# A change to a kernel

A Trainium2 kernel in raw Bass. Each change is traced through the code before it is run; then its result is given, and at the end why.

## The inputs

From the reference program:

~~~python
kernel_name = 'mk_prb_d1_jaxref_r8_63418c'
_drawn_inputs = setup_inputs
def setup_inputs(seed: int=0):
    np.random.seed(seed)
    _w = jnp.asarray
    def _L0_attn_setup():
        import jax, jax.numpy as jnp
        import numpy as np
        import math
        D_MODEL = 128
        NUM_HEADS = 16
        THETA = 10000.0
        def _rope(x, theta):
            n, d_k = (x.shape[-2], x.shape[-1])
            powers = jnp.arange(0, d_k, 2, dtype=jnp.float32) / d_k
            freqs = 1.0 / theta ** powers
            t = jnp.arange(n, dtype=jnp.float32)
            angles = jnp.outer(t, freqs)
            cos = jnp.cos(angles).astype(x.dtype)
            sin = jnp.sin(angles).astype(x.dtype)
            x_even = x[..., 0::2]
            x_odd = x[..., 1::2]
            rot_even = x_even * cos - x_odd * sin
            rot_odd = x_even * sin + x_odd * cos
            return jnp.stack([rot_even, rot_odd], axis=-1).reshape(x.shape)
        key = jax.random.key(seed)
        ks = jax.random.split(key, 5)
        B, N, D = (2, 256, D_MODEL)
        std = math.sqrt(2.0 / (D + D))
        x = jax.random.normal(ks[0], (B, N, D), dtype=jnp.float32)
        wq = jax.random.normal(ks[1], (D, D), dtype=jnp.float32) * std
        wk = jax.random.normal(ks[2], (D, D), dtype=jnp.float32) * std
        wv = jax.random.normal(ks[3], (D, D), dtype=jnp.float32) * std
        wo = jax.random.normal(ks[4], (D, D), dtype=jnp.float32) * std
        return {'x': x, 'wq': wq, 'wk': wk, 'wv': wv, 'wo': wo}
    _L0_attn_in = _L0_attn_setup()
    def _L0_ffn_setup():
        import jax, jax.numpy as jnp
        import numpy as np
        B, S, K, N = (8, 1024, 128, 128)
        key = jax.random.key(seed)
        k1, k2, k3, k4 = jax.random.split(key, 4)
        x = jax.random.normal(k1, (B, S, K), dtype=jnp.float32)
        CB = jnp.clip(jnp.round(jax.random.normal(k2, (N, K), dtype=jnp.float32) * 42.0), -127.0, 127.0)
        SCB = jax.random.uniform(k3, (N,), dtype=jnp.float32, minval=0.5, maxval=2.0)
        bias = jax.random.normal(k4, (N,), dtype=jnp.float32) * 0.02
        return {'x': x, 'CB': CB, 'SCB': SCB, 'bias': bias}
    _L0_ffn_in = _L0_ffn_setup()
    _d = {'L0_attn_x': _L0_attn_in['x'], 'L0_attn_wq': _L0_attn_in['wq'], 'L0_attn_wk': _L0_attn_in['wk'], 'L0_attn_wv': _L0_attn_in['wv'], 'L0_attn_wo': _L0_attn_in['wo'], 'L0_ffn_CB': _L0_ffn_in['CB'], 'L0_ffn_SCB': _L0_ffn_in['SCB'], 'L0_ffn_bias': _L0_ffn_in['bias']}
    _x0 = _d['L0_attn_x']
    _d['L0_attn_x'] = jax.random.normal(jax.random.fold_in(jax.random.key(seed), 1), (2, 1024, 128), dtype=_x0.dtype)
    del _x0
    return _d
def setup_inputs(seed=0):
    import zlib
    import numpy as np
    out = dict(_drawn_inputs(seed))
    spreads = {}
    factors = {'L0_attn_wq': 2.761, 'L0_attn_wk': 2.711, 'L0_ffn_bias': 8.0}
    for name, (base, spread) in spreads.items():
        noise = np.random.default_rng([zlib.crc32(name.encode()), seed]).standard_normal(out[name].shape)
        drawn = base * np.exp(spread * noise) if base else spread * noise
        out[name] = jnp.asarray(drawn.astype(out[name].dtype))
    for name, factor in factors.items():
        out[name] = (out[name] * factor).astype(out[name].dtype)
    return out
~~~

## The kernel

This version passes the check below. Parts that the changes do not touch are left out, as marked.

~~~python
from contextlib import ExitStack
import numpy as np
import concourse.bass as bass
from concourse import mybir
P = 128
BATCH, SEQ, DM = 2, 1024, 128
HEADS, DH = 16, 8
TILES = BATCH * SEQ // P
TPB = SEQ // P
HALF = 512
QUAD = 4
QUADS = BATCH * HEADS // QUAD
SLOTS = 3
PARTS = 3
GROUP = PARTS * DH
STACK = PARTS * GROUP
SHIFT = STACK
NSHIFT = 2
SCALE = float(1.0 / np.sqrt(np.float32(DH)))
EPS = 1e-5
LOWEST = -3.0e38
TWO_ONES = float(np.frombuffer(np.array([0x3F803F80], np.uint32).tobytes(), np.float32)[0])
F32 = mybir.dt.float32
BF16 = mybir.dt.bfloat16
ALU = mybir.AluOpType
ACT = mybir.ActivationFunctionType
FULL, D0, D1, D2 = range(4)
STEPS = [(D0, 0, 0), (D1, 0, None), (D2, 0, None)]
STEPS += [(FULL, 1, kb) for kb in range(4)]
STEPS += [(D0, 1, 4), (D1, 1, None), (D2, 1, None)]
NSTEPS = len(STEPS)
BANKS = [2 if kind == D2 else 4 for kind, _, _ in STEPS]
BANK_END = [sum(BANKS[:s + 1]) for s in range(NSTEPS)]
NBANKS = sum(BANKS)
MASKS = [{FULL: 0, D0: 1, D1: 2, D2: 1}[kind] for kind, _, _ in STEPS]
MASK_END = [sum(MASKS[:s + 1]) for s in range(NSTEPS)]
NMASKS = sum(MASKS)
LAST = {0: 2, 1: 9}
FIRST = {0: 0, 1: 3}
LAG = 2
B_RING = 3
P_RING = 5
UNITS = []
# ... lines 44 to 46 left out
NUNITS = len(UNITS)
HALF_UNITS = sum(t < TPB // 2 for t, _ in UNITS)
def units_after():
    blocks = [(t + 1) * len(heads) for t, heads in UNITS]
    out, u, work = [], 0, 0
    for n in range(NBANKS):
        k = 0
        while u < NUNITS and work + blocks[u] / 2 <= sum(blocks) * (n + 1) / NBANKS:
            work += blocks[u]
            u += 1
            k += 1
        out.append(k)
    out[-1] += NUNITS - u
    return out
def unit_place(u, j):
    t, heads = UNITS[u]
    w = (t + 1) * P
    pitch = HALF if len(heads) == 2 else 256 if t == 1 else w
    return (j - heads[0]) * pitch, w
GROUPS = TILES // 2
EARLY = {2: 0, 8: 1, 14: 2, 20: 3, 26: 4, 31: 5}
TURN_BACK, PROJECT = 2, 4
def attention_ffn_kernel(nc, x, weights, rope, scb, bias, out):
    ctx = ExitStack()
    with ctx:
        def sb(name, shape, dt):
            return ctx.enter_context(nc.sbuf_tensor(name, shape, dt))
        def sem(name):
            return ctx.enter_context(nc.semaphore(name))
        x_sb = sb("x_sb", [P, TILES, DM], F32)
        xn = sb("xn", [P, TILES, DM], F32)
        xnT = sb("xnT", [P, TILES * P], F32)
        w_sb = sb("w_sb", [P, 7, DM], F32)
        rope_sb = sb("rope_sb", [P, 2, SEQ], F32)
        scb_sb = sb("scb_sb", [P, DM], F32)
        bias_sb = sb("bias_sb", [P, DM], F32)
# ... lines 83 to 90 left out
        rot = sb("rot", [P, 2, HALF], F32)
        rest = sb("rest", [P, 2, HALF], F32)
        v_all = sb("v_all", [P, TILES, DM], F32)
        va = sb("va", [P, TPB, QUAD, 32], F32)
        qs = sb("qs", [P, SLOTS, 2, QUAD, HALF], BF16)
        ks = sb("ks", [P, SLOTS, 2, QUAD, HALF], BF16)
# ... lines 97 to 101 left out
        ot = sb("ot", [P, QUADS, SEQ], F32)
        rden = sb("rden", [P, 2, 2 * HEADS], F32)
        on = sb("on", [P, 2, 2 * DM], F32)
        onT = sb("onT", [P, 2, 2 * DM], F32)
        parts = ot[:, QUADS // 2:, :].rearrange("p a b -> p (a b)").bitcast(BF16)\
            .rearrange("p (r n t) -> p r n t", r=2, t=HALF)
        def part(c, n):
            return parts[:, (c // 2) % 2, 5 * (c % 2) + n, :]
        masked_scores = prod[:, :, :, :].rearrange("p u m q -> p u (m q)")
        y_sb = xn
        psA = ctx.enter_context(nc.psum_tensor("psA", [P, 4 * HALF], F32))
        psB = ctx.enter_context(nc.psum_tensor("psB", [P, B_RING * HALF], F32))
        psV = ctx.enter_context(nc.psum_tensor("psV", [P, HALF], F32))
        scratch = nc.dram_tensor("scratch", [4, HEADS, DH, PARTS, BATCH * SEQ], BF16)
        def bank_a(n):
            return psA[:, n * HALF:(n + 1) * HALF]
        def bank_b(n):
            return psB[:, n * HALF:(n + 1) * HALF]
        def round_bank(r, w):
            if r % 2:
                return bank_a(w)
            return bank_b(w) if w < 3 else psV[:, :]
        def result_bank(g, n):
            if g < GROUPS - 1:
                return bank_a(n)
            return bank_b(n) if n < 3 else psV[:, :]
        x_in = [sem(f"x_in{g}") for g in range(4)]
        w_in = sem("w_in")
        rope_in = sem("rope_in")
# ... lines 131 to 133 left out
        pads_ready = sem("pads_ready")
        wq_scaled = sem("wq_scaled")
        cb_scaled = sem("cb_scaled")
# ... lines 137 to 139 left out
        xn_ready = sem("xn_ready")
        xn_turned = sem("xn_turned")
        xnT_ready = sem("xnT_ready")
        projected = sem("projected")
        products = sem("products")
        rotated = sem("rotated")
        part1 = sem("part1")
        rest1 = sem("rest1")
        part2 = sem("part2")
        part3 = sem("part3")
        part_again = sem("part_again")
        scratch_out = [sem(f"scratch_out{r}") for r in range(4)]
        v_projected = sem("v_projected")
        v_ready = sem("v_ready")
        xb_ready = sem("xb_ready")
        stack_in = [sem(f"stack_in{h}") for h in range(2)]
        a_filled = sem("a_filled")
        a_drained = sem("a_drained")
        split_step = sem("split_step")
        shift_split = sem("shift_split")
# ... lines 160 to 175 left out
        passed = sem("passed")
        def wait(eng, semaphore, value, alone=False):
            if isinstance(value, int) and value <= 0:
                return
            eng.wait_ge(semaphore, value)
            if alone and not isinstance(value, int):
                eng.sem_inc(passed, 1)
        STACK_DMAS = 7
        SHIFT_DMAS = 4
        ROUND_DMAS = 4
        block = ctx.enter_context(nc.Block())
        @block.sync
        def _(sp):
# ... lines 189 to 191 left out
            def store_parts(r):
                b, hf = divmod(r, 2)
                tok = b * SEQ + hf * HALF
                for w in range(4):
                    c = 2 * r + (w == 3)
                    sp.wait_ge(part3, c + 1)
                    if w < 3:
                        sp.wait_ge(part_again, 2 * r + 2)
                    n = w if w < 3 else 5
                    sp.dma_start(scratch[w, :, :, :, tok:tok + HALF].rearrange("h d p t -> (h d) p t"),
                                 parts[:, r % 2, n:n + PARTS, :]).then_inc(scratch_out[r], 16)
            def load_stack(i, hf):
                slot, heads, tok = i % SLOTS, (i % 4) * QUAD, (i // 4) * SEQ + hf * HALF
                for g in range(PARTS):
                    for w, stack in ((g, qs), (3, ks)):
                        sp.dma_start(stack[g * GROUP:(g + 1) * GROUP, bass.ds(slot, 1), hf, :, :].rearrange("r o h t -> r (o h) t"),
                                     scratch[w, bass.ds(heads, QUAD), :, :, bass.ds(tok, HALF)]
                                     .rearrange("h d p t -> (d p) h t")).then_inc(stack_in[hf], 16)
                sp.dma_start(qs[SHIFT:SHIFT + NSHIFT, bass.ds(slot, 1), hf, :, :].rearrange("r o h t -> r (o h) t"),
                             qs[SHIFT + NSHIFT:SHIFT + 2 * NSHIFT, bass.ds(slot, 1), hf, :, :].rearrange("r o h t -> r (o h) t"))\
                    .then_inc(stack_in[hf], 16)
            def store_shifts(i, hf):
                slot = i % SLOTS
                wait(sp, shift_turned[hf], i + 1, alone=True)
                for blk in range(4):
                    dst = qs[SHIFT:SHIFT + NSHIFT, bass.ds(slot, 1), hf, :, :]
                    dst = dst.rearrange("r o h (t k q) -> r o (h t) k q", k=4, q=32)[:, :, :, blk, :]
                    sp.dma_start(dst, shiftsT[32 * blk:32 * blk + 32, hf, :]).then_inc(shift_in[hf], 16)
            for hf in range(2):
                store_parts(hf)
                sp.wait_ge(scratch_out[hf], 16 * ROUND_DMAS)
                sp.wait_ge(pads_ready, 2)
                load_stack(0, hf)
            sp.wait_ge(pads_ready, 4)
            for hf in range(2):
                sp.wait_ge(stack_in[hf], 16 * STACK_DMAS)
                load_stack(1, hf)
            store_shifts(0, 0)
            for r in range(2, 4):
                store_parts(r)
            for r in range(2, 4):
                sp.wait_ge(scratch_out[r], 16 * ROUND_DMAS)
            sp.wait_ge(pads_ready, 6)
            def body(i):
                store_shifts(i, 1)
                for hf in range(2):
                    wait(sp, stack_in[hf], (i + 2) * (16 * STACK_DMAS), alone=True)
                wait(sp, b_filled, i * NBANKS, alone=True)
                for hf in range(2):
                    load_stack(i + 2, hf)
                store_shifts(i + 1, 0)
            body(0)
            with sp.Fori(1, QUADS - 2) as i:
                body(i)
            store_shifts(6, 1)
            store_shifts(7, 0)
            store_shifts(7, 1)
            ov = out.rearrange("(t p) d -> p t d", p=P)
            for g in range(GROUPS):
                sp.wait_ge(y_ready, g + 1)
                sp.dma_start(ov[:, 2 * g:2 * g + 2, :], y_sb[:, 2 * g:2 * g + 2, :]).then_inc(y_out, 16)
            sp.wait_ge(y_out, 16 * GROUPS)
        @block.gpsimd
        def _(pool):
# ... lines 256 to 259 left out
            pool.memset(exponent[:, :], -0.5).then_inc(rstd_step, 1)
            def pads(slot):
                pool.memset(qs[:, slot, :, :, :].rearrange("p a h t -> p (a h t)").bitcast(F32), 0.0)\
                    .then_inc(pads_ready, 1)
                pool.memset(ks[:, slot, :, :, :].rearrange("p a h t -> p (a h t)").bitcast(F32), TWO_ONES)\
                    .then_inc(pads_ready, 1)
            pads(0)
            for g in range(4):
                bt = slice(4 * g, 4 * g + 4)
                pool.wait_ge(ln_step, 2 * g + 2)
                pool.tensor_scalar(var_eps[:, bt], mv[:, bt, 1], EPS, None, ALU.add).then_inc(rstd_step, 1)
                pool.wait_ge(rstd_step, g + 2)
                pool.tensor_tensor(rstd[:, bt], var_eps[:, bt], exponent[:, bt], ALU.pow).then_inc(rstd_ready, 1)
            pool.memset(cmask[:, :], 0.0).then_inc(cmask_ready, 1)
            pool.wait_ge(cmask_ready, 1)
            pool.affine_select(out=cmask[:, SEQ - P:SEQ], in_=cmask[:, SEQ - P:SEQ], compare_op=ALU.is_ge,
                               fill=LOWEST, base=0, pattern=[[-1, P]], channel_multiplier=1).then_inc(cmask_ready, 1)
            def third_part(c):
                pool.wait_ge(part2, c + 1)
                if c >= 4:
                    pool.wait_ge(scratch_out[c // 2 - 2], 16 * ROUND_DMAS)
                pool.tensor_tensor(part(c, 2), rest[:, c % 2, :], part(c, 1), ALU.subtract).then_inc(part3, 1)
            for c in range(4):
                third_part(c)
            pads(1)
            for c in range(4, 8):
                third_part(c)
            pads(2)
            pool.memset(va[:, :, :, :], 0.0).then_inc(cb_scaled, 1)
            pool.wait_ge(vec_in, 32)
            pool.wait_ge(w_in, 16)
            pool.tensor_scalar(scb_sb[:, :], scb_sb[:, :], 1.0 / 127.0, None, ALU.mult).then_inc(cb_scaled, 1)
            pool.wait_ge(cb_scaled, 2)
            pool.memset(va[:, :, :, DH:DH + 1], 1.0).then_inc(cb_scaled, 1)
            pool.tensor_tensor(w_sb[:, 6, :], w_sb[:, 6, :], scb_sb[:, :], ALU.mult).then_inc(cb_scaled, 1)
            def split_maxima(i, hf):
                n = 2 * i + hf
                wait(pool, a_drained, i * NUNITS + (NUNITS if hf else HALF_UNITS))
                if hf == 0:
                    wait(pool, shift_turned[0], i, alone=True)
                else:
                    wait(pool, shift_turned[1], i, alone=True)
                pool.tensor_scalar(shifts[:, hf, 0:16], mx[:, hf, :], -1.0, None, ALU.mult).then_inc(split_step, 1)
                pool.wait_ge(split_step, 2 * n + 1)
                pool.tensor_tensor(mrest[:, hf, :], mx[:, hf, :], shifts[:, hf, 0:16], ALU.add).then_inc(split_step, 1)
                wait(pool, split_step, 2 * n + 2, alone=True)
                pool.tensor_scalar(shifts[:, hf, 16:32], mrest[:, hf, :], -1.0, None, ALU.mult).then_inc(shift_split, 1)
            def copy_v(i, hf):
                tiles, ch = (i // 4) * TPB + hf * 4, (i % 4) * (QUAD * DH)
                src = v_all[:, bass.ds(tiles, 4), bass.ds(ch, QUAD * DH)].rearrange("p t (h d) -> p t h d", d=DH)
                pool.tensor_copy(va[:, hf * 4:hf * 4 + 4, :, 0:DH], src).then_inc(va_ready, 1)
            def mask(i, s):
                kind = STEPS[s][0]
                buf = ring[:, s % P_RING, :]
                wait(pool, exp_done, i * NBANKS + BANK_END[s], alone=True)
                if kind == D2:
                    views = [buf[:, 0:QUAD * 256].rearrange("p (h q) -> p h q", h=QUAD)[:, :, 0:P]]
                else:
                    blocks = buf.rearrange("p (h k q) -> p h k q", h=QUAD, k=4)
                    views = [blocks[:, :, k, :] for k in ((0,) if kind == D0 else (0, 3))]
                for view in views:
                    pool.affine_select(out=view, in_=view, compare_op=ALU.is_ge, fill=0.0, base=0,
                                       pattern=[[0, QUAD], [1, P]], channel_multiplier=-1).then_inc(masked, 1)
            def body(i, more):
                split_maxima(i, 1)
                wait(pool, pv_done, i * NSTEPS - 3)
                copy_v(i, 0)
                mask(i, 0)
                mask(i, 1)
                wait(pool, pv_done, i * NSTEPS)
                copy_v(i, 1)
                mask(i, 2)
                if more:
                    split_maxima(i + 1, 0)
                mask(i, 7)
                mask(i, 8)
                mask(i, 9)
            split_maxima(0, 0)
            pool.wait_ge(xn_ready, TILES)
            pool.tensor_tensor(x_sb[:, :, :], x_sb[:, :, :], bias_sb[:, :].unsqueeze(1).to_broadcast([P, TILES, DM]),
                               ALU.add).then_inc(xb_ready, 1)
            pool.wait_ge(v_ready, 4)
            body(0, True)
            with pool.Fori(1, QUADS - 1) as i:
                body(i, True)
            body(QUADS - 1, False)
        @block.scalar
        def _(act):
            act.dma_start(w_sb[:, :, :], weights).then_inc(w_in, 16)
            act.dma_start(rope_sb[:, :, :], rope).then_inc(rope_in, 16)
            act.dma_start(scb_sb[:, :], scb.partition_broadcast(P)).then_inc(vec_in, 16)
            act.dma_start(bias_sb[:, :], bias.partition_broadcast(P)).then_inc(vec_in, 16)
            act.wait_ge(w_in, 16)
            act.activation(w_sb[:, 0:2, :], w_sb[:, 0:2, :], ACT.Copy, scale=SCALE).then_inc(wq_scaled, 1)
            for g in range(4):
                act.wait_ge(xn_turned, g + 1)
                act.activation(xnT[:, g * HALF:(g + 1) * HALF], bank_a(g), ACT.Copy).then_inc(xnT_ready, 1)
            def parts_of(c, source, n):
                act.activation(part(c, n), source[:, c % 2, :], ACT.Copy).then_inc((part1, part2)[n], 1)
            def again(c, n):
                if c % 2 == 0:
                    act.activation(part(c, 3 + n), (rot, rest)[n][:, c % 2, :], ACT.Copy).then_inc(part_again, 1)
            for c in range(9):
                if c < 8:
                    act.wait_ge(rotated, c + 1)
                    if c >= 4:
                        act.wait_ge(scratch_out[c // 2 - 2], 16 * ROUND_DMAS)
                    parts_of(c, rot, 0)
                    again(c, 0)
                if c >= 1:
                    act.wait_ge(rest1, c)
                    parts_of(c - 1, rest, 1)
                    again(c - 1, 1)
            for g in range(4):
                act.wait_ge(v_projected, g + 1)
                act.activation(v_all[:, 4 * g:4 * g + 4, :].rearrange("p t d -> p (t d)"), round_bank(4, g),
                               ACT.Copy).then_inc(v_ready, 1)
            def exps(i, s, then=None):
                wait(act, pv_done, i * NSTEPS + s - P_RING + 1)
                for n in range(BANK_END[s] - BANKS[s], BANK_END[s]):
                    k = n - (BANK_END[s] - BANKS[s])
                    wait(act, b_filled, i * NBANKS + n + 1)
                    act.activation(ring[:, s % P_RING, k * HALF:(k + 1) * HALF], bank_b(n % B_RING), ACT.Exp)\
                        .then_inc(exp_done, 1)
                    if then:
                        then(n)
            def save(i, hf):
                wait(act, pv_done, i * NSTEPS + LAST[hf] + 1)
                act.activation(ot[:, bass.ds(i, 1), hf * HALF:(hf + 1) * HALF].rearrange("p o q -> p (o q)"),
                               psV[:, :], ACT.Copy).then_inc(ot_saved, 1)
            def body(i, first):
                for s in range(NSTEPS):
                    exps(i, s)
                    if s == LAG - 1 and not first:
                        save(i - 1, 1)
                    if s == LAST[0] + LAG:
                        save(i, 0)
            def copy_turned(g):
                act.wait_ge(on_turned, g + 1)
                if g >= 2:
                    act.wait_ge(y_filled, g - 1)
                act.activation(onT[:, g % 2, :], result_bank(g, 2)[:, 0:2 * P], ACT.Copy).then_inc(onT_ready, 1)
            body(0, True)
            with act.Fori(1, QUADS - 1) as i:
# ... lines 404 to 415 left out
        def _(dve):
            def statistics(g):
                dve.wait_ge(x_in[g], 16)
                for t in range(4 * g, 4 * g + 4):
                    last = dve.bn_stats(stats[:, t, :], x_sb[:, t, :])
                last.then_inc(ln_step, 1)
                dve.wait_ge(ln_step, 2 * g + 1)
                for t in range(4 * g, 4 * g + 4):
                    last = dve.bn_aggr(mv[:, t, :], stats[:, t, :])
                last.then_inc(ln_step, 1)
            def normalise(g):
                dve.wait_ge(rstd_ready, g + 1)
                for t in range(4 * g, 4 * g + 4):
                    dve.tensor_scalar(xn[:, t, :], x_sb[:, t, :], mv[:, t, 0:1], rstd[:, t:t + 1],
                                      ALU.subtract, ALU.mult).then_inc(xn_ready, 1)
            statistics(0)
            for g in range(4):
                if g < 3:
                    statistics(g + 1)
                normalise(g)
            def leave(c):
                dve.wait_ge(part1, c + 1)
                if c >= 2:
                    dve.wait_ge(part3, c - 1)
                    if c % 2 == 0:
                        dve.wait_ge(part_again, c)
                dve.tensor_tensor(rest[:, c % 2, :], rot[:, c % 2, :], part(c, 0),
                                  ALU.subtract).then_inc(rest1, 1)
            dve.wait_ge(rope_in, 16)
            for c in range(8):
                r, w = divmod(c, 2)
                cols = slice((r % 2) * HALF, (r % 2 + 1) * HALF)
                dve.wait_ge(projected, c + 1)
                for m in range(2):
                    dve.tensor_tensor(prod[:, c % 2, m, :], round_bank(r, 2 * w + m), rope_sb[:, m, cols],
                                      ALU.mult).then_inc(products, 1)
                dve.wait_ge(products, 2 * c + 2)
                if c >= 2 and c % 2 == 0:
                    dve.wait_ge(part_again, c - 1)
                dve.tensor_tensor(rot[:, c % 2, :], prod[:, c % 2, 0, :], prod[:, c % 2, 1, :],
                                  ALU.add).then_inc(rotated, 1)
                if c >= 1:
                    leave(c - 1)
            leave(7)
            def maximum(i, u):
                t, heads = UNITS[u]
                wait(dve, a_filled, i * NUNITS + u + 1, alone=True)
                for j in heads:
                    at, w = unit_place(u, j)
                    col = j * 4 + t % 4
                    last = dve.tensor_tensor_reduce(masked_scores[:, u % 2, at:at + w],
                                                    psA[:, (u % 2) * SEQ + at:(u % 2) * SEQ + at + w],
                                                    cmask[:, SEQ - w:SEQ], 1.0, LOWEST, ALU.add, ALU.max,
                                                    mx[:, t // 4, col:col + 1])
                last.then_inc(a_drained, 1)
            def turn_shifts(i, hf):
                wait(dve, shift_split, 2 * i + hf + 1)
                wait(dve, shift_in[hf], i * (16 * SHIFT_DMAS))
                dve.transpose(shiftsT[:, hf, :], shifts[:, hf, :]).then_inc(shift_turned[hf], 1)
            def body(i, more):
                if not more:
                    turn_shifts(i, 1)
                    return
                for u in range(NUNITS):
                    if u == 1:
                        turn_shifts(i, 1)
                    if u == HALF_UNITS + 2:
                        turn_shifts(i + 1, 0)
                    maximum(i + 1, u)
# ... lines 485 to 487 left out
                    turn_shifts(0, 0)
                maximum(0, u)
            body(0, True)
            with dve.Fori(1, QUADS - 1) as i:
                body(i, True)
            body(QUADS - 1, False)
            dve.wait_ge(xb_ready, 1)
            def normalise_heads(g):
                dve.wait_ge(o_turned, g + 1)
                both = psA[:, 0:SEQ] if g < GROUPS - 1 else psB[:, 0:SEQ]
                heads = both.rearrange("p (h c) -> p h c", c=32)
                if g >= 2:
                    dve.wait_ge(on_turned, g - 1)
                dve.reciprocal(rden[:, g % 2, :], heads[:, :, DH]).then_inc(recip_ready, 1)
                dve.wait_ge(recip_ready, g + 1)
                dve.tensor_tensor(on[:, g % 2, :].rearrange("p (h d) -> p h d", d=DH), heads[:, :, 0:DH],
                                  rden[:, g % 2, :].unsqueeze(2).to_broadcast([P, 2 * HEADS, DH]),
                                  ALU.mult).then_inc(on_ready, 1)
            def result(g):
                dve.wait_ge(y_filled, g + 1)
                dve.tensor_tensor(y_sb[:, 2 * g:2 * g + 2, :].rearrange("p t d -> p (t d)"),
                                  result_bank(g, 3)[:, 0:2 * P],
                                  x_sb[:, 2 * g:2 * g + 2, :].rearrange("p t d -> p (t d)"),
                                  ALU.add).then_inc(y_ready, 1)
            for g in range(GROUPS - 2):
                normalise_heads(g)
# ... lines 514 to 519 left out
        def _(pe):
            pe.wait_ge(ident_ready, 2)
            def turn_rows(g):
                for t in range(4 * g, 4 * g + 4):
                    pe.wait_ge(xn_ready, t + 1)
                    mm = pe.transpose(bank_a(g)[:, (t % 4) * P:(t % 4 + 1) * P], xn[:, t, :], ident[:, :])
                mm.then_inc(xn_turned, 1)
            def project_round(r):
                pe.wait_ge(xnT_ready, 4 if r else 1)
                if r >= 2:
                    pe.wait_ge(products, 8 * (r - 1) - 4)
                for w in range(4):
                    mm = pe.matmul(round_bank(r, w), w_sb[:, w, :], xnT[:, r * HALF:(r + 1) * HALF],
                                   start=True, stop=True)
                    if w % 2:
                        mm.then_inc(projected, 1)
            turn_rows(0)
            pe.wait_ge(wq_scaled, 1)
            project_round(0)
            for g in range(1, 4):
                turn_rows(g)
            for r in range(1, 4):
                project_round(r)
            pe.wait_ge(products, 12)
            for t in range(TILES):
                mm = pe.matmul(round_bank(4, t // 4)[:, (t % 4) * P:(t % 4 + 1) * P], xnT[:, t * P:(t + 1) * P],
                               w_sb[:, 4, :], start=True, stop=True)
                if t % 4 == 3:
                    mm.then_inc(v_projected, 1)
            def stack(tensor, i, j, start, size):
                half, at = divmod(start, HALF)
                return tensor[:, bass.ds(i % SLOTS, 1), half, j, at:at + size].rearrange("p o t -> p (o t)")
            def scores(i, u):
                t, heads = UNITS[u]
                if u in (0, HALF_UNITS):
                    wait(pe, stack_in[u // HALF_UNITS], (i + 1) * (16 * STACK_DMAS))
                wait(pe, a_drained, i * NUNITS + u - 1)
                for j in heads:
                    at, w = unit_place(u, j)
                    for k in range(0, w, HALF):
                        mm = pe.matmul(psA[:, (u % 2) * SEQ + at + k:(u % 2) * SEQ + at + min(k + HALF, w)],
                                       stack(qs, i, j, t * P, P), stack(ks, i, j, k, min(HALF, w - k)),
                                       start=True, stop=True)
                mm.then_inc(a_filled, 1)
            def shifted(i, s, k):
                kind, hf, kb = STEPS[s]
# ... lines 566 to 581 left out
            def values(i, s):
# ... lines 583 to 597 left out
                for b, q0, pitch, at in pieces:
                    for j in range(QUAD):
                        src = ring[:, s % P_RING, j * pitch + at:j * pitch + at + HALF - q0]
                        mm = pe.matmul(psV[32 * j:32 * j + 32, q0:HALF], va[:, b, j, :], src,
                                       start=(s == FIRST[hf]), stop=(s == LAST[hf]))
                mm.then_inc(pv_done, 1)
            after = units_after()
            def body(i, first, more, then=None):
                u = 0
                for s in range(NSTEPS):
                    for k in range(BANKS[s]):
                        n = BANK_END[s] - BANKS[s] + k
                        shifted(i, s, k)
                        if k == 1:
                            if s >= LAG:
                                values(i, s - LAG)
                            elif not first:
                                values(i - 1, NSTEPS + s - LAG)
                        if more:
                            for _ in range(after[n]):
                                scores(i + 1, u)
                                u += 1
                        if then:
                            then(n)
            pe.wait_ge(products, 16)
            for u in range(NUNITS):
                scores(0, u)
            pe.wait_ge(v_ready, 4)
            body(0, True, True)
            with pe.Fori(1, QUADS - 1) as i:
                body(i, False, True)
            def turn(g):
                pe.wait_ge(ot_saved, QUADS if g < 4 else 2 * QUADS - 1 if g < 6 else 2 * QUADS)
                if g == 0:
                    pe.wait_ge(a_drained, QUADS * NUNITS)
                elif g < GROUPS - 1:
                    pe.wait_ge(on_ready, g)
                b, q = divmod(2 * g, TPB)
                for m in range(2):
                    for k in range(4):
                        mm = pe.transpose(result_bank(g, m)[:, k * P:(k + 1) * P],
                                          ot[:, 4 * b + k, (q + m) * P:(q + m + 1) * P], ident[:, :])
                mm.then_inc(o_turned, 1)
            def turn_back(g):
                pe.wait_ge(on_ready, g + 1)
                if 0 < g < GROUPS - 1:
                    pe.wait_ge(onT_ready, g)
                for m in range(2):
                    mm = pe.transpose(result_bank(g, 2)[:, m * P:(m + 1) * P], on[:, g % 2, m * P:(m + 1) * P],
                                      ident[:, :])
                mm.then_inc(on_turned, 1)
            def project(g):
                pe.wait_ge(onT_ready, g + 1)
                if 0 < g < GROUPS - 1:
                    pe.wait_ge(y_ready, g)
                for m in range(2):
                    t, dst = 2 * g + m, result_bank(g, 3)[:, m * P:(m + 1) * P]
                    pe.matmul(dst, xnT[:, t * P:(t + 1) * P], w_sb[:, 6, :], start=True, stop=False)
                    mm = pe.matmul(dst, onT[:, g % 2, m * P:(m + 1) * P], w_sb[:, 5, :], start=False, stop=True)
                mm.then_inc(y_filled, 1)
            def early(n):
                if n - PROJECT in EARLY:
                    project(EARLY[n - PROJECT])
                if n - TURN_BACK in EARLY:
                    turn_back(EARLY[n - TURN_BACK])
                if n in EARLY:
                    turn(EARLY[n])
            pe.wait_ge(cb_scaled, 4)
            body(QUADS - 1, False, False, then=early)
            for s in range(NSTEPS - LAG, NSTEPS):
# ... lines 668 to 674 left out
def rope_tables():
    powers = np.arange(0, DH, 2, dtype=np.float32) / np.float32(DH)
    freqs = (np.float32(1.0) / np.power(np.float32(10000.0), powers)).astype(np.float32)
    angles = np.outer(np.arange(SEQ, dtype=np.float32), freqs).astype(np.float32)
    cos, sin = np.cos(angles), np.sin(angles)
    table = np.empty((P, 2, SEQ), np.float32)
    for ch in range(P):
        f = (ch % DH) // 2
        table[ch, 0] = cos[:, f]
        table[ch, 1] = sin[:, f] if ch % 2 else -sin[:, f]
    return table
def kernel(L0_attn_x, L0_attn_wq, L0_attn_wk, L0_attn_wv, L0_attn_wo, L0_ffn_CB, L0_ffn_SCB, L0_ffn_bias):
# ... lines 687 to 700 left out
    args = [nc.dram_tensor(n, a.shape, mybir.dt.from_np(a.dtype), kind="ExternalInput").ap() for n, a in arrays.items()]
    y = nc.dram_tensor("y", (BATCH * SEQ, DM), F32, kind="ExternalOutput").ap()
# ... lines 703 to 706 left out
~~~

## The check

Each version is built for the chip and then run in the instruction-level simulator with its race detector on. The run must end, and the outputs must be finite and agree with the reference within bounds. A version can fail by a data race, a semaphore race, a deadlock, NaN or inf, wrong values, a read of memory that it has not written, or a refusal by the build. The simulator fills memory that was never written with NaN and refuses most reads of bytes that still belong to an earlier tile.

## Change 1, to the kernel above

~~~diff
--- before.py
+++ after.py
@@ -66,6 +66,9 @@
 GROUPS = TILES // 2
 EARLY = {2: 0, 8: 1, 14: 2, 20: 3, 26: 4, 31: 5}
 TURN_BACK, PROJECT = 2, 4
+TASKS = [("late", 4), ("late", 5), ("v", 0), ("v", 1), ("ffn", 0), ("ffn", 1), ("late", 6), ("late", 7)]
+TASK_AFTER = {3: 2, 5: 3, 8: 4, 10: 5, 12: 6, 14: 7}
+LATE = 4
 def attention_ffn_kernel(nc, x, weights, rope, scb, bias, out):
     ctx = ExitStack()
     with ctx:
@@ -121,6 +124,12 @@
             if r % 2:
                 return bank_a(w)
             return bank_b(w) if w < 3 else psV[:, :]
+        def task_bank(n, m):
+            return round_bank(0, 2 * (n % 2) + m)
+        def raw(c, m):
+            at = 8 * (c % 2) + 4 * m
+            return xn[:, at:at + 4, :].rearrange("p t d -> p (t d)")
+        ffn_sb = ot[:, 2:4, :]
         def result_bank(g, n):
             if g < GROUPS - 1:
                 return bank_a(n)
@@ -149,8 +158,12 @@
         part3 = sem("part3")
         part_again = sem("part_again")
         scratch_out = [sem(f"scratch_out{r}") for r in range(4)]
-        v_projected = sem("v_projected")
-        v_ready = sem("v_ready")
+        pads0_ready = sem("pads0_ready")
+        task_filled = sem("task_filled")
+        task_saved = sem("task_saved")
+        late_step = sem("late_step")
+        late_rotated = sem("late_rotated")
+        late_rest = sem("late_rest")
         xb_ready = sem("xb_ready")
         stack_in = [sem(f"stack_in{h}") for h in range(2)]
         a_filled = sem("a_filled")
@@ -220,18 +233,15 @@
             for hf in range(2):
                 store_parts(hf)
                 sp.wait_ge(scratch_out[hf], 16 * ROUND_DMAS)
-                sp.wait_ge(pads_ready, 2)
+                sp.wait_ge(pads0_ready, 2)
                 load_stack(0, hf)
-            sp.wait_ge(pads_ready, 4)
+            sp.wait_ge(pads_ready, 2)
             for hf in range(2):
                 sp.wait_ge(stack_in[hf], 16 * STACK_DMAS)
                 load_stack(1, hf)
             store_shifts(0, 0)
-            for r in range(2, 4):
-                store_parts(r)
-            for r in range(2, 4):
-                sp.wait_ge(scratch_out[r], 16 * ROUND_DMAS)
-            sp.wait_ge(pads_ready, 6)
+            store_parts(2)
+            sp.wait_ge(pads_ready, 4)
             def body(i):
                 store_shifts(i, 1)
                 for hf in range(2):
@@ -241,6 +251,9 @@
                     load_stack(i + 2, hf)
                 store_shifts(i + 1, 0)
             body(0)
+            store_parts(3)
+            for r in range(2, 4):
+                sp.wait_ge(scratch_out[r], 16 * ROUND_DMAS)
             with sp.Fori(1, QUADS - 2) as i:
                 body(i)
             store_shifts(6, 1)
@@ -263,7 +276,6 @@
                     .then_inc(pads_ready, 1)
                 pool.memset(ks[:, slot, :, :, :].rearrange("p a h t -> p (a h t)").bitcast(F32), TWO_ONES)\
                     .then_inc(pads_ready, 1)
-            pads(0)
             for g in range(4):
                 bt = slice(4 * g, 4 * g + 4)
                 pool.wait_ge(ln_step, 2 * g + 2)
@@ -274,24 +286,33 @@
             pool.wait_ge(cmask_ready, 1)
             pool.affine_select(out=cmask[:, SEQ - P:SEQ], in_=cmask[:, SEQ - P:SEQ], compare_op=ALU.is_ge,
                                fill=LOWEST, base=0, pattern=[[-1, P]], channel_multiplier=1).then_inc(cmask_ready, 1)
-            def third_part(c):
-                pool.wait_ge(part2, c + 1)
-                if c >= 4:
-                    pool.wait_ge(scratch_out[c // 2 - 2], 16 * ROUND_DMAS)
-                pool.tensor_tensor(part(c, 2), rest[:, c % 2, :], part(c, 1), ALU.subtract).then_inc(part3, 1)
-            for c in range(4):
-                third_part(c)
-            pads(1)
-            for c in range(4, 8):
-                third_part(c)
-            pads(2)
-            pool.memset(va[:, :, :, :], 0.0).then_inc(cb_scaled, 1)
             pool.wait_ge(vec_in, 32)
             pool.wait_ge(w_in, 16)
             pool.tensor_scalar(scb_sb[:, :], scb_sb[:, :], 1.0 / 127.0, None, ALU.mult).then_inc(cb_scaled, 1)
+            pool.memset(va[:, :, :, :], 0.0).then_inc(cb_scaled, 1)
             pool.wait_ge(cb_scaled, 2)
+            pool.tensor_tensor(w_sb[:, 6, :], w_sb[:, 6, :], scb_sb[:, :], ALU.mult).then_inc(cb_scaled, 1)
             pool.memset(va[:, :, :, DH:DH + 1], 1.0).then_inc(cb_scaled, 1)
-            pool.tensor_tensor(w_sb[:, 6, :], w_sb[:, 6, :], scb_sb[:, :], ALU.mult).then_inc(cb_scaled, 1)
+            def third_part(c):
+                pool.wait_ge(part2, c + 1)
+                if c >= LATE:
+                    pool.wait_ge(scratch_out[c // 2 - 2], 16 * ROUND_DMAS)
+                left = rest[:, c % 2, :] if c < LATE else raw(c, 1)
+                pool.tensor_tensor(part(c, 2), left, part(c, 1), ALU.subtract).then_inc(part3, 1)
+            def rotate(c):
+                n, cols = c - LATE, slice((c // 2 % 2) * HALF, (c // 2 % 2 + 1) * HALF)
+                pool.wait_ge(task_saved, TASKS.index(("late", c)) + 1)
+                for m in range(2):
+                    pool.tensor_tensor(raw(c, m), raw(c, m), rope_sb[:, m, cols], ALU.mult).then_inc(late_step, 1)
+                pool.wait_ge(late_step, 2 * n + 2)
+                pool.tensor_tensor(raw(c, 0), raw(c, 0), raw(c, 1), ALU.add).then_inc(late_rotated, 1)
+            def leave(c):
+                pool.wait_ge(part1, c + 1)
+                pool.tensor_tensor(raw(c, 1), raw(c, 0), part(c, 0), ALU.subtract).then_inc(late_rest, 1)
+            pads(1)
+            for c in range(LATE):
+                third_part(c)
+            pool.wait_ge(rope_in, 16)
             def split_maxima(i, hf):
                 n = 2 * i + hf
                 wait(pool, a_drained, i * NUNITS + (NUNITS if hf else HALF_UNITS))
@@ -331,14 +352,38 @@
                 mask(i, 2)
                 if more:
                     split_maxima(i + 1, 0)
+                if isinstance(i, int) and i == 0:
+                    third_part(7)
+                    base(0)
+                    base(1)
                 mask(i, 7)
                 mask(i, 8)
                 mask(i, 9)
+            def base(step):
+                if step == 0:
+                    pool.wait_ge(xn_ready, TILES)
+                    pool.tensor_tensor(x_sb[:, :, :], x_sb[:, :, :],
+                                       bias_sb[:, :].unsqueeze(1).to_broadcast([P, TILES, DM]),
+                                       ALU.add).then_inc(xb_ready, 1)
+                else:
+                    pool.wait_ge(xb_ready, 1)
+                    pool.wait_ge(task_saved, TASKS.index(("ffn", 1)) + 1)
+                    pool.tensor_tensor(x_sb[:, :, :].rearrange("p t d -> p (t d)"),
+                                       x_sb[:, :, :].rearrange("p t d -> p (t d)"),
+                                       ffn_sb.rearrange("p a b -> p (a b)"), ALU.add).then_inc(xb_ready, 1)
+            rotate(4)
+            rotate(5)
+            leave(4)
+            leave(5)
+            third_part(4)
+            third_part(5)
             split_maxima(0, 0)
-            pool.wait_ge(xn_ready, TILES)
-            pool.tensor_tensor(x_sb[:, :, :], x_sb[:, :, :], bias_sb[:, :].unsqueeze(1).to_broadcast([P, TILES, DM]),
-                               ALU.add).then_inc(xb_ready, 1)
-            pool.wait_ge(v_ready, 4)
+            pads(2)
+            rotate(6)
+            rotate(7)
+            leave(6)
+            leave(7)
+            third_part(6)
             body(0, True)
             with pool.Fori(1, QUADS - 1) as i:
                 body(i, True)
@@ -351,29 +396,58 @@
             act.dma_start(bias_sb[:, :], bias.partition_broadcast(P)).then_inc(vec_in, 16)
             act.wait_ge(w_in, 16)
             act.activation(w_sb[:, 0:2, :], w_sb[:, 0:2, :], ACT.Copy, scale=SCALE).then_inc(wq_scaled, 1)
-            for g in range(4):
+            def turned_rows(g):
                 act.wait_ge(xn_turned, g + 1)
                 act.activation(xnT[:, g * HALF:(g + 1) * HALF], bank_a(g), ACT.Copy).then_inc(xnT_ready, 1)
-            def parts_of(c, source, n):
-                act.activation(part(c, n), source[:, c % 2, :], ACT.Copy).then_inc((part1, part2)[n], 1)
-            def again(c, n):
+            def parts_of(c, n):
+                if c < LATE:
+                    act.wait_ge((rotated, rest1)[n], c + 1)
+                    source = (rot, rest)[n][:, c % 2, :]
+                else:
+                    act.wait_ge((late_rotated, late_rest)[n], c - LATE + 1)
+                    act.wait_ge(scratch_out[c // 2 - 2], 16 * ROUND_DMAS)
+                    source = raw(c, n)
+                act.activation(part(c, n), source, ACT.Copy).then_inc((part1, part2)[n], 1)
                 if c % 2 == 0:
-                    act.activation(part(c, 3 + n), (rot, rest)[n][:, c % 2, :], ACT.Copy).then_inc(part_again, 1)
-            for c in range(9):
-                if c < 8:
-                    act.wait_ge(rotated, c + 1)
-                    if c >= 4:
-                        act.wait_ge(scratch_out[c // 2 - 2], 16 * ROUND_DMAS)
-                    parts_of(c, rot, 0)
-                    again(c, 0)
+                    act.activation(part(c, 3 + n), source, ACT.Copy).then_inc(part_again, 1)
+            def save_task(n):
+                kind, c = TASKS[n]
+                act.wait_ge(task_filled, n + 1)
+                if kind == "late" and c >= LATE + 2:
+                    act.wait_ge(part3, c - 1)
+                for m in range(2):
+                    if kind == "late":
+                        dst = raw(c, m)
+                    elif kind == "v":
+                        dst = v_all[:, 8 * c + 4 * m:8 * c + 4 * m + 4, :].rearrange("p t d -> p (t d)")
+                    else:
+                        dst = ffn_sb[:, c, m * HALF:(m + 1) * HALF]
+                    last = act.activation(dst, task_bank(n, m), ACT.Copy)
+                last.then_inc(task_saved, 1)
+            turned_rows(0)
+            turned_rows(1)
+            for c in range(LATE + 1):
+                if c < LATE:
+                    parts_of(c, 0)
                 if c >= 1:
-                    act.wait_ge(rest1, c)
-                    parts_of(c - 1, rest, 1)
-                    again(c - 1, 1)
-            for g in range(4):
-                act.wait_ge(v_projected, g + 1)
-                act.activation(v_all[:, 4 * g:4 * g + 4, :].rearrange("p t d -> p (t d)"), round_bank(4, g),
-                               ACT.Copy).then_inc(v_ready, 1)
+                    parts_of(c - 1, 1)
+            turned_rows(2)
+            turned_rows(3)
+            save_task(0)
+            save_task(1)
+            parts_of(4, 0)
+            save_task(2)
+            parts_of(5, 0)
+            save_task(3)
+            parts_of(4, 1)
+            save_task(4)
+            parts_of(5, 1)
+            save_task(5)
+            save_task(6)
+            save_task(7)
+            parts_of(6, 0)
+            parts_of(7, 0)
+            parts_of(6, 1)
             def exps(i, s, then=None):
                 wait(act, pv_done, i * NSTEPS + s - P_RING + 1)
                 for n in range(BANK_END[s] - BANKS[s], BANK_END[s]):
@@ -390,6 +464,8 @@
             def body(i, first):
                 for s in range(NSTEPS):
                     exps(i, s)
+                    if s == 2 and first:
+                        parts_of(7, 1)
                     if s == LAG - 1 and not first:
                         save(i - 1, 1)
                     if s == LAST[0] + LAG:
@@ -428,11 +504,15 @@
                 for t in range(4 * g, 4 * g + 4):
                     dve.tensor_scalar(xn[:, t, :], x_sb[:, t, :], mv[:, t, 0:1], rstd[:, t:t + 1],
                                       ALU.subtract, ALU.mult).then_inc(xn_ready, 1)
+            dve.memset(qs[:, 0, :, :, :].rearrange("p a h t -> p (a h t)").bitcast(F32), 0.0).then_inc(pads0_ready, 1)
+            dve.memset(ks[:, 0, :, :, :].rearrange("p a h t -> p (a h t)").bitcast(F32), TWO_ONES)\
+                .then_inc(pads0_ready, 1)
             statistics(0)
-            for g in range(4):
-                if g < 3:
-                    statistics(g + 1)
-                normalise(g)
+            statistics(1)
+            normalise(0)
+            normalise(1)
+            statistics(2)
+            statistics(3)
             def leave(c):
                 dve.wait_ge(part1, c + 1)
                 if c >= 2:
@@ -442,7 +522,7 @@
                 dve.tensor_tensor(rest[:, c % 2, :], rot[:, c % 2, :], part(c, 0),
                                   ALU.subtract).then_inc(rest1, 1)
             dve.wait_ge(rope_in, 16)
-            for c in range(8):
+            for c in range(LATE):
                 r, w = divmod(c, 2)
                 cols = slice((r % 2) * HALF, (r % 2 + 1) * HALF)
                 dve.wait_ge(projected, c + 1)
@@ -456,7 +536,9 @@
                                   ALU.add).then_inc(rotated, 1)
                 if c >= 1:
                     leave(c - 1)
-            leave(7)
+            leave(LATE - 1)
+            normalise(2)
+            normalise(3)
             def maximum(i, u):
                 t, heads = UNITS[u]
                 wait(dve, a_filled, i * NUNITS + u + 1, alone=True)
@@ -491,7 +573,8 @@
             with dve.Fori(1, QUADS - 1) as i:
                 body(i, True)
             body(QUADS - 1, False)
-            dve.wait_ge(xb_ready, 1)
+            dve.wait_ge(xb_ready, 2)
+            dve.wait_ge(part3, 8)
             def normalise_heads(g):
                 dve.wait_ge(o_turned, g + 1)
                 both = psA[:, 0:SEQ] if g < GROUPS - 1 else psB[:, 0:SEQ]
@@ -525,27 +608,39 @@
                     mm = pe.transpose(bank_a(g)[:, (t % 4) * P:(t % 4 + 1) * P], xn[:, t, :], ident[:, :])
                 mm.then_inc(xn_turned, 1)
             def project_round(r):
-                pe.wait_ge(xnT_ready, 4 if r else 1)
-                if r >= 2:
-                    pe.wait_ge(products, 8 * (r - 1) - 4)
+                pe.wait_ge(xnT_ready, r + 1)
                 for w in range(4):
                     mm = pe.matmul(round_bank(r, w), w_sb[:, w, :], xnT[:, r * HALF:(r + 1) * HALF],
                                    start=True, stop=True)
                     if w % 2:
                         mm.then_inc(projected, 1)
             turn_rows(0)
+            turn_rows(1)
             pe.wait_ge(wq_scaled, 1)
             project_round(0)
-            for g in range(1, 4):
-                turn_rows(g)
-            for r in range(1, 4):
-                project_round(r)
-            pe.wait_ge(products, 12)
-            for t in range(TILES):
-                mm = pe.matmul(round_bank(4, t // 4)[:, (t % 4) * P:(t % 4 + 1) * P], xnT[:, t * P:(t + 1) * P],
-                               w_sb[:, 4, :], start=True, stop=True)
-                if t % 4 == 3:
-                    mm.then_inc(v_projected, 1)
+            project_round(1)
+            pe.wait_ge(products, 8)
+            turn_rows(2)
+            turn_rows(3)
+            def task(n):
+                kind, c = TASKS[n]
+                if n < 2:
+                    pe.wait_ge(xnT_ready, 3)
+                else:
+                    pe.wait_ge(xnT_ready, 4)
+                    pe.wait_ge(task_saved, n - 1)
+                if kind == "late":
+                    for m in range(2):
+                        mm = pe.matmul(task_bank(n, m), w_sb[:, 2 * (c % 2) + m, :],
+                                       xnT[:, (c // 2) * HALF:(c // 2 + 1) * HALF], start=True, stop=True)
+                else:
+                    if kind == "ffn":
+                        pe.wait_ge(cb_scaled, 4)
+                    for t in range(TPB):
+                        at = (TPB * c + t) * P
+                        mm = pe.matmul(task_bank(n, t // 4)[:, (t % 4) * P:(t % 4 + 1) * P], xnT[:, at:at + P],
+                                       w_sb[:, 4 if kind == "v" else 6, :], start=True, stop=True)
+                mm.then_inc(task_filled, 1)
             def stack(tensor, i, j, start, size):
                 half, at = divmod(start, HALF)
                 return tensor[:, bass.ds(i % SLOTS, 1), half, j, at:at + size].rearrange("p o t -> p (o t)")
@@ -619,10 +714,13 @@
                                 u += 1
                         if then:
                             then(n)
-            pe.wait_ge(products, 16)
+            task(0)
+            task(1)
             for u in range(NUNITS):
                 scores(0, u)
-            pe.wait_ge(v_ready, 4)
+                if u in TASK_AFTER:
+                    task(TASK_AFTER[u])
+            pe.wait_ge(task_saved, len(TASKS))
             body(0, True, True)
             with pe.Fori(1, QUADS - 1) as i:
                 body(i, False, True)
@@ -651,9 +749,8 @@
                 if 0 < g < GROUPS - 1:
                     pe.wait_ge(y_ready, g)
                 for m in range(2):
-                    t, dst = 2 * g + m, result_bank(g, 3)[:, m * P:(m + 1) * P]
-                    pe.matmul(dst, xnT[:, t * P:(t + 1) * P], w_sb[:, 6, :], start=True, stop=False)
-                    mm = pe.matmul(dst, onT[:, g % 2, m * P:(m + 1) * P], w_sb[:, 5, :], start=False, stop=True)
+                    dst = result_bank(g, 3)[:, m * P:(m + 1) * P]
+                    mm = pe.matmul(dst, onT[:, g % 2, m * P:(m + 1) * P], w_sb[:, 5, :], start=True, stop=True)
                 mm.then_inc(y_filled, 1)
             def early(n):
                 if n - PROJECT in EARLY:
~~~

### Trace

1. Diff in order.
 - Constants: `TASKS` (8 entries), `TASK_AFTER`, `LATE`.
 - Helpers: `task_bank` (bank_b 0..2 and psV), `raw` (views of `xn`), `ffn_sb` (`ot[:, 2:4]`).
 - Semaphores: `v_projected` and `v_ready` go; `pads0_ready`, `task_filled`, `task_saved`, `late_*` arrive.
 - SP: pad counts lowered; `store_parts(3)` moves after `body(0)`.
 - Pool: `pads(0)` removed, scb/va setup moved, `rotate`/`leave`/`third_part` for chunks 4..7, and `base` in two steps.
 - ACT: `turned_rows`, `parts_of`, `save_task`, in a new order.
 - DVE: memsets of slot 0, statistics and normalise regrouped, rope loop cut to 4, waits `xb_ready` 2 and `part3` 8.
 - PE: rounds 0 and 1 only, `task(n)`, score loop interleaved, `products 16` wait removed, ffn matmul removed from `project`.

2. Task operands. Task 0 is chunk 4 and task 1 is chunk 5; `c // 2` is 2, so both read `xnT` columns 1024..1535, which `turned_rows(2)` writes. `xnT_ready` 3 covers that. Task 6 reads columns 1536..2047 under `xnT_ready` 4. Task 0 writes bank_b 0 and 1, task 1 writes bank_b 2 and psV. Round 0 used those, and `pe.wait_ge(products, 8)` closes them. Task n≥2 waits `task_saved` n-1: task 2 waits 1, task 7 waits 6, which is the previous user of its bank pair.

3. Does `raw` overwrite `xn` that is still needed? `raw(4, m)` is tiles 0..7 and `raw(5, m)` tiles 8..15. ACT issues `save_task(0)` and `save_task(1)` after `turned_rows(3)`, which waits `xn_turned` 4, so PE has read all 16 tiles. For chunk 6, `part3` ≥ 5 means `third_part(4)` has read `raw(4, 1)`; chunk 7 waits 6. `y_sb` is the same memory, and DVE waits `part3` 8 first. Closed.

4. `ffn_sb` is `ot[:, 2:4]`. `save_task` 4 and 5 write it; `base(1)` reads it under `task_saved` 6. ACT's `save(2, ...)` rewrites row 2 only after `pv_done` of quad 2. Pool reaches its later masks only after `base(1)` in its first body. No overlap with `parts`, which is rows 4..7.

5. Progress. Pool's `leave(4)` needs `part1` 5, from ACT's `parts_of(4, 0)`, which needs `late_rotated` 1, from `rotate(4)`, which needs `task_saved` 1. ACT's `save_task(6)` needs `part3` 5, from `third_part(4)`, which needs `part2` 5, issued earlier on ACT. Pool's `split_maxima(0, 0)` needs only the first-half units, and PE's tasks among the early ones need `task_saved` at most 2. SP's `store_parts(2)` needs `part3` 6 and `part_again` 6 (chunks 0, 2, 4, twice each). In `body(0)`, `split_maxima(1, 0)` precedes `third_part(7)`, so SP's `store_shifts(1, 0)` can pass before `store_parts(3)`. No cycle appears.

6. Removed waits on v. Pool drops `v_ready` 4, but `rotate(7)` waits `task_saved` 8, which covers `v_all`. PE waits `task_saved` 8 before `body(0)`. `cb_scaled` still reaches 4, with the zero memset of `va` and the scb multiply both under 2 before the dependent pair. Fine.

7. Removed wait `products 16` on PE, and with it the old `xnT_ready` 4. What now protects psA when the first scores write it? PE transposes in `turn_rows(2)` and `turn_rows(3)` write bank_a(2) and bank_a(3). ACT reads them in `turned_rows(2)` and `turned_rows(3)`, raising `xnT_ready` to 3 and 4. The PE stream is then: task 0 waits 3; task 1 waits 3; `scores(0, 0)`; `scores(0, 1)`; and only after u = 3 does task 2 wait `xnT_ready` 4.

8. Score waits by hand. u = 0: `stack_in[0]` ≥ 112; `a_drained` value -1, so `wait` returns. It writes `psA[0:1024]` at most, banks 0 and 1, whose last readers (products of round 1) are closed by `products` 8. u = 1: value 0, so `wait` returns again; `HALF_UNITS` counts all units with t < 4, so it is above 1 and there is no stack wait. Unit 1 writes from column 1024, banks 2 and 3. Bank 2 is drained, since `xnT_ready` 3 was met. Bank 3 holds the rows that `turned_rows(3)` reads.

9. Does unit 1 touch bank 3? The lines filling `UNITS` are left out. `unit_place` gives two-head units a pitch of 512, which puts their second head at column 1536, bank 3. A four-head t = 1 unit at pitch 256 ends at column 2047, also bank 3. Only a unit within 512 columns would stay clear, which is unlikely for unit 1 (u = 0 being t = 0). If not unit 1, unit 3 would write the same banks, still before task 2; it waits `a_drained` 2, which follows only maxima.

10. Could `stack_in[0]` order it indirectly? It needs `scratch_out[0]`, `pads0_ready` 2, and before them `part3` 2 and `part_again` 2. These come from chunks 0 and 1: ACT's `parts_of` for those chunks, Pool's `third_part(1)`, DVE's `leave(1)`. On ACT they are issued before `turned_rows(2)`, hence before `turned_rows(3)`. Nothing on the path follows the bank 3 read. Could `a_drained` help? DVE's `maximum` waits only `a_filled`, and DVE's `normalise(3)` precedes the read rather than following it.

11. So ACT's read of bank_a(3) and PE's matmul into it have no edge between them. PE has proof only of `xnT_ready` 3, and the read is ACT's next instruction. Tasks 0 and 1 probably give ACT time to finish, so values may come out right, but time is not an order. The Trainium skill's PSUM page has a TensorE write and a ScalarE access to one bank and quadrant at once as a collision that must be guarded with a semaphore.

12. Weighing. Buffers, counts and progress elsewhere close. The unordered pair on psA bank 3 holds on every schedule as a missing edge. The remaining uncertainty is the hidden `UNITS` layout and how the detector treats accesses separated only in time. The forecast is a data race.

Verdict before the run: it fails with a data race (chance of passing: 14 in 100).

### Result

The version failed with a data race.

~~~text
PsumBankConflict: PSUM bank conflict (core 0): PE WRITE(psA) and the earlier Activation READ(psA) both use PSUM bank 3, partitions 0-31, and nothing orders them: the earlier instruction is Activation instruction #21 and engine PE is only synchronized with Activation instructions through #20.
Prior Instruction I-732 : ACT Activation wait:S[xn_turned]>=4 out=[dt.float32@xnT_set+1536:[[2048, 128], [1, 512]]] in=[dt.float32@psA_set+1536:[[2048, 128], [1, 512]], 0, 1, 0] func=ActivationFunctionType.Copy  update:S[xnT_ready]++1
Current Instruction I-1664 :  PE Matmult out=[dt.float32@psA_set+1536:[[2048, 128], [1, 256]]] in=[dt.bfloat16@ks_set+1024:[[12288, 128], [1, 256]], dt.bfloat16@qs_set+1152:[[12288, 128], [1, 128]]] start_tensor_calc=True stop_tensor_calc=True tile_size=(128, 128) tile_position=(0, 0) 
~~~

## Trying a fix

Steps 7 to 11 found it. The prior access, Activation #21 (I-732, waiting xn_turned>=4), is turned_rows(3) reading psA from column 1536; PE's I-1664 is a score matmul there. PE knows ACT only through #20, the xnT_ready 3 that tasks 0 and 1 await. It must have 4 before the scores.

~~~diff
--- before.py
+++ after.py
@@ -717,4 +717,5 @@
             task(0)
             task(1)
+            pe.wait_ge(xnT_ready, 4)
             for u in range(NUNITS):
                 scores(0, u)
~~~

The fourth increment of xnT_ready comes from the bank 3 read itself, so every score matmul follows it. It cannot deadlock: turned_rows(3) needs only xn_turned 4, which PE raises before task(0), and the earlier ACT work needs no score. Counts and slots are unchanged. The race stopped the run early, so a second fault in the interleaved tasks, the late chunks or the shift chain could still show; by the printed lines these close, though some unit layout and turn points are left out. Chance of passing: 82 in 100.

The patched version passed the check.

The pass confirms that the missing edge was the fault and that no second one lay behind it in the simulator; the patched version was not run on a chip. The patch cures the race and keeps the interleaved tasks. It gives up one overlap: `scores(0, 0)`, which by step 8 stays in banks 0 and 1, now also follows ACT's bank 3 read. A wait just before `scores(0, 1)` would likely be enough, but that was not tried.

## Why change 1 failed

The deciding rule, in the message and in the Trainium skill's page on PSUM, is that accesses by two engines to one bank and quadrant must be ordered; the page's guard is a semaphore. Before the change, `project_round(1)` waited for `xnT_ready` 4, which put every later PE write after ACT's bank 3 read; `products` 16, before the scores, put them after DVE's reads of round 3. The change lowered the first to `r + 1`, moved `turn_rows(3)` behind `project_round(1)`, and removed the second, so that no wait for `xnT_ready` 4 was left between `turn_rows(3)` and the first scores.

On a chip, an overlap raises a collision and corrupts the read; whether the intervening tasks would leave an overlap is not run.

The trace in hindsight. The forecast was right. Steps 7, 8, 10 and 11 decided it and hold: PE has proof only of `xnT_ready` 3 when it writes bank 3, and no indirect order runs through `stack_in[0]` or `a_drained`.

Step 9 rested on the left-out `UNITS` lines. The message settles its doubt about bank 3: the 256-wide write fits "a four-head t = 1 unit at pitch 256". Step 12's doubt about a pair kept apart only by time is settled too, since the checker asks for an edge. Step 5's freedom from cycles leaned on the unseen unit counts; the pass of the patched version supports it.

To carry over. When a change reorders a startup pipeline and drops waits, list for each PSUM bank the last access by another engine and check that the next access is ordered after that very one, by a wait for its semaphore count or through a chain of other waits. A count raised by the access before it is not enough.
